# A change to a kernel

A Trainium2 kernel in raw Bass. Each change is traced through the code before it is run; then its result is given, and at the end why.

## The inputs

The reference program's inputs, by name, type and shape:

~~~text
x: float32 [1250, 512]
src: int32 [40000]
dst: int32 [40000]
edge_type_4: int32 [40000]
L0_gnn_self_W: float32 [512, 512]
L0_gnn_self_b: float32 [512]
L0_gnn_rel_W: float32 [4, 512, 512]
L0_gnn_rel_b: float32 [4, 512]
L0_gnn_ln1_w: float32 [512]
L0_gnn_ln1_b: float32 [512]
L0_gnn_W1: float32 [512, 1024]
L0_gnn_b1: float32 [1024]
L0_gnn_W2: float32 [1024, 512]
L0_gnn_b2: float32 [512]
L0_gnn_ln2_w: float32 [512]
L0_gnn_ln2_b: float32 [512]
L0_mix_Wq: float32 [512, 512]
L0_mix_bq: float32 [512]
L0_mix_Wk: float32 [512, 512]
L0_mix_bk: float32 [512]
L0_mix_Wv: float32 [512, 512]
L0_mix_bv: float32 [512]
L0_mix_Wp: float32 [512, 512]
L0_mix_bp: float32 [512]
L0_ffn_w_gate: float32 [1408, 512]
L0_ffn_w_up: float32 [1408, 512]
L0_ffn_w_down: float32 [512, 1408]
~~~

## The kernel

This version passes the check below. Parts that the changes do not touch are left out, as marked.

~~~python
from contextlib import ExitStack
import numpy as np
import concourse.bass as bass
from concourse import mybir
F32, F32R, F16, I32 = mybir.dt.float32, mybir.dt.float32r, mybir.dt.float16, mybir.dt.int32
ALU, ACT, AX = mybir.AluOpType, mybir.ActivationFunctionType, mybir.AxisListType
EPS = 1e-5
N, D, E, R, HEADS = 1250, 512, 40000, 4, 8
P = 128
T, NT = 10, 125
C = D // P
DH = D // HEADS
FF1, FFN = 2 * D, 1408
K1, KF = FF1 // P, FFN // P
GROUPS_PER_TILE, GW = 4, 32
# ... lines 16 to 18 left out
ROUND, HALF = 10, 5
# ... lines 20 to 24 left out
def program(nc, a, out):
# ... lines 26 to 28 left out
    with top:
        def sem(name):
            return top.enter_context(nc.semaphore(name))
        def tensors(stack):
            return lambda name, shape, dt=F32: stack.enter_context(nc.sbuf_tensor(name, shape, dt))
        bank = [top.enter_context(nc.psum_tensor(f"bank{i}", [P, 512], F32)) for i in range(8)]
        sb = tensors(top)
# ... lines 36 to 38 left out
        st = ExitStack()
        sb = tensors(st)
        ctxbd = sb("ctxbd", [P, 4, P])
        ksumbd = sb("ksumbd", [P, 4, P])
        st.close()
        sb = tensors(top)
# ... lines 45 to 52 left out
        st = ExitStack()
        sb = tensors(st)
        wrawA = [sb(f"wrawA{s}", [P, K1 * P]) for s in range(2)]
        tmpA = [sb(f"tmpA{s}", [P, CHW]) for s in range(2)]
        at = sb("at", [P, CHW])
# ... lines 58 to 64 stand in the diff
        qs = sb("qs", [P, 5, KF])
        low = ExitStack()
        sb = tensors(low)
        xn = sb("xn", [NT, T, D])
        qT = sb("qT", [P, C, N])
        st = ExitStack()
        sb = tensors(st)
        wstage = sb("wstage", [P, 3, C, D])
        ei = sb("ei", [P, 3, EB, P], I32)
# ... lines 74 to 77 left out
        gbi = sb("gbi", [P, G + 1], I32)
        tni = sb("tni", [P, EB], I32)
        tn = sb("tn", [P, EB])
        tnr = sb("tnr", [P, EB])
        ga = sb("ga", [P, G + 1])
        gv = sb("gv", [P, EB, 2, G + 1])
# ... lines 84 to 107 stand in the diff
        idx = sb("idx", [P, 2, HALF], I32)
        gb = sb("gb", [P, G + 1])
        bounds = sb("bounds", [1, 2 * (G + 1)], I32)
# ... lines 111 to 117 stand in the diff
        zero16 = sb("zero16", [P, D], F16)
        one16 = sb("one16", [P, 2], F16)
        ones = sb("ones", [P, 2])
# ... lines 121 to 124 left out
        rdeg = sb("rdeg", [NT, 1])
        st6 = sb("st6", [NT, 6])
        mv = sb("mv", [NT, 2])
        sd = sb("sd", [NT, 1])
        rs = sb("rs", [NT, 1])
        st.close()
        st = ExitStack()
        sb = tensors(st)
# ... lines 133 to 135 left out
        sb = tensors(up)
# ... lines 137 to 142 left out
        sb = tensors(st)
# ... lines 144 to 146 left out
        st = ExitStack()
        sb = tensors(st)
# ... lines 149 to 151 left out
        sb = tensors(up)
# ... lines 153 to 163 left out
        sb = tensors(st)
        whD, wlD = [sb("whD0", [P, KF * P], F32R)], [sb("wlD0", [P, KF * P], F32R)]
        outTD = sb("outTD", [P, N])
        whD.append(sb("whD1", [P, KF * P], F32R))
        wlD.append(sb("wlD1", [P, KF * P], F32R))
        wrawD = [wrawD0, sb("wrawD1", [P, KF * P])]
        wqD = [wqD0, sb("wqD1", [P, KF * P])]
        st.close()
# ... lines 172 to 175 left out
        def S(name):
            if name not in s:
                s[name] = sem(name)
            return s[name]
# ... lines 180 to 186 stand in the diff
            var_ready=1, sd_ready=1, x1_ready=1, soft_step=6, tail_step=7)
        def cur(name, i, k=1):
            return PER_TILE[name] * (i + 1) + k
        def prev(name, i):
            return PER_TILE[name] * (i + 1)
        def start_credit(eng, names):
            for n in names:
                eng.sem_inc(S(n), PER_TILE[n])
        def transposes(dst_bank, src_of, n, rows, cols, width):
            for c in range(n):
                last = nc.tensor.transpose(dst_bank[0:cols, c * width:c * width + rows], src_of(c), ident[0:rows, 0:rows])
            return last
        def bview(b, n, w):
            return b[:, 0:n * w].rearrange("p (c w) -> p c w", c=n)
        TS, QK, SPS, AGG, CTX = bank[1], (bank[2], bank[3]), bank[4], bank[5], (bank[6], bank[7])
        TP = bank[0]
        SUMT = (TS, bank[3], TS, TS)
        CNT = bank[0][:, 504:505]
        DEG = bank[0][0:NT, 506:508]
        MARK = bank[0][:, 508:509]
        CREDIT = 4
        PASS_COUNTS = dict(loaded=0) | {k: CREDIT for k in ("whi", "wlo", "mm", "wT", "quant", "outT", "backT", "backed", "used")}
        class Pass:
# ... lines 210 to 226 left out
            def cur(self, what, u, k=None):
                m = self.per[what]
                return u * m + (self.base[what] + (m if k is None else k))
            def prev(self, what, u):
                return u * self.per[what] + self.base[what]
# ... lines 232 to 241 left out
        TB = (bank[6], bank[7])
        XB = bank[3:6]
        MB = ((bank[0], bank[1], bank[2]), (bank[3], bank[4], bank[5]))
# ... lines 245 to 249 left out
        def f32(v):
            return v.bitcast(F32)
# ... lines 252 to 262 left out
        def _(sp):
            xv = x.rearrange("(t p) f -> p t f", p=NT)
            for h in range(2):
                ts = slice(h * T // 2, (h + 1) * T // 2)
                sp.dma_start(xn[0:112, ts, :], xv[0:112, ts, :]).then_inc(S(f"x_loaded{h}"), 16)
                sp.dma_start(xn[112:NT, ts, :], xv[112:NT, ts, :]).then_inc(S(f"x_loaded{h}"), 16)
            sp.wait_ge(S("epad"), 1)
            full = (EB - 1) * P
            rest = E // P - full
            for n, v in enumerate((src, dst, typ)):
                sp.dma_start(ei[:, n, 0:EB - 1, :], v[0:full * P].rearrange("(b t e) -> t b e", t=P, e=P)).then_inc(S("edges_loaded"), 16)
                sp.dma_start(ei[0:rest, n, EB - 1, :], v[full * P:(full + rest) * P].rearrange("(t e) -> t e", e=P)).then_inc(S("edges_loaded"), 16)
                sp.dma_start(ei[rest:rest + 1, n, EB - 1, 0:E % P], v[(full + rest) * P:E].rearrange("(t e) -> t e", t=1)).then_inc(S("edges_loaded"), 16)
            for n, m in enumerate(("q", "k", "v")):
                sp.dma_start(wstage[:, n, :, :], a["L0_mix_W" + m].rearrange("(b p) f -> p b f", p=P)).then_inc(S(f"w{m}_loaded"), 16)
            for n, v in (("bq", "L0_mix_bq"), ("bk", "L0_mix_bk"), ("bv", "L0_mix_bv"),
                         ("self_b", "L0_gnn_self_b"), ("ln1_w", "L0_gnn_ln1_w"), ("ln1_b", "L0_gnn_ln1_b")):
                sp.dma_start(bcast[n][:, :], a[v].rearrange("(o f) -> o f", o=1).broadcast_to([NT, D])).then_inc(S("biases_loaded"), 16)
            for r in range(R):
                sp.dma_start(relb[r * GW:(r + 1) * GW, :], a["L0_gnn_rel_b"][r:r + 1, :].broadcast_to([GW, D])).then_inc(S("biases_loaded"), 16)
            sp.dma_start(selfW[:, :, :], a["L0_gnn_self_W"].rearrange("(c p) f -> p c f", p=P)).then_inc(S("selfW_loaded"), 16)
            sp.dma_start(b1c[:, :], a["L0_gnn_b1"].rearrange("(c p) -> p c", p=P), allow_slow_non_contiguous=True).then_inc(S("biases_loaded"), 16)
            for h in range(2):
                ts = slice(h * T // 2, (h + 1) * T // 2)
                sp.wait_ge(S("xlo_ready"), (h + 1) * T // 2)
                sp.wait_ge(S("xhi_ready"), (h + 1) * T // 2)
                sp.dma_start(xg.rearrange("(t p) f -> p t f", p=NT)[:, ts, :], xgst[:, ts, :]).then_inc(xg_stored[h], 16)
            sp.wait_ge(S("wT_ps"), 3 * C)
            sp.wait_ge(S("bound_int"), 1)
            sp.wait_ge(S("edge_out"), 2)
            sp.wait_ge(S("consts_vec"), N_CONSTS)
            for k in range(2):
                sp.wait_ge(xg_stored[k], 16)
            for r in range(R):
                sp.wait_ge(S("group_done"), cur("group_done", 0, r + 1))
                sp.dma_start(relW[:, r * C:(r + 1) * C, :], a["L0_gnn_rel_W"][r].rearrange("(c p) f -> p c f", p=P)).then_inc(S("relW_loaded"), 16)
            def load(p, u, sl):
                sp.wait_ge(p.s(p.raw_free, sl), p.prev(p.raw_free, u))
# ... lines 301 to 303 left out
                sp.dma_start(dst_ap, p.src(u, sl)).then_inc(p.s("loaded", sl), 16)
            def load_pass(p):
                with sp.Fori(0, p.U) as u:
                    for sl in range(2):
# ... lines 308 to 313 stand in the diff
            sp.wait_ge(S("pair_ready"), W1.U)
            for sl in range(2):
                load(WP, 0, sl)
            for sl in range(2):
                sp.wait_ge(W2.s("wlo", sl), W2.cur("wlo", W2.U - 1))
            sp.dma_start(yx[0:112, :, :], xv[0:112, :, :]).then_inc(S("x_again"), 16)
            sp.dma_start(yx[112:NT, :, :], xv[112:NT, :, :]).then_inc(S("x_again"), 16)
            for sl in range(2):
                sp.wait_ge(W2.s("mm", sl), W2.cur("mm", W2.U - 1))
            for n in bcast2:
                sp.dma_start(bcast2[n][:, :], row("L0_mix_bp" if n == "bp" else "L0_gnn_" + n)).then_inc(S("bias2_loaded"), 16)
# ... lines 325 to 328 left out
            for sl in range(2):
                sp.wait_ge(GU.s("mm", sl), GU.cur("mm", GU.U - 1))
# ... lines 331 to 335 left out
            for o in range(2 * WD.U):
                sp.wait_ge(WD.s("backed", o % 2), WD.cur("backed", o // 2))
                sp.dma_start(ov[0:112, :, o * P:(o + 1) * P], yx[0:112, :, o * P:(o + 1) * P]).then_inc(S("out_stored"), 16)
                sp.dma_start(ov[112:NT, :, o * P:(o + 1) * P], yx[112:NT, :, o * P:(o + 1) * P]).then_inc(S("out_stored"), 16)
            sp.wait_ge(S("out_stored"), 16 * 4 * WD.U)
        @block.gpsimd
        def _(pool):
# ... lines 343 to 349 left out
            nc.gpsimd.iota(gbi[:, 0:G], pattern=[[NT, T], [GW, 4]], base=0, channel_multiplier=0).then_inc(S("consts_iota"), 1)
            nc.gpsimd.memset(gbi[:, G:G + 1], N).then_inc(S("consts_iota"), 1)
            nc.gpsimd.iota(tni[:, :], pattern=[[P, EB]], base=0, channel_multiplier=1).then_inc(S("consts_iota"), 1)
            nc.gpsimd.iota(ikey[:, :], pattern=[[KEY, R], [1, GW]], base=0, channel_multiplier=0).then_inc(S("consts_iota"), 1)
            nc.gpsimd.iota(gmi[:, :, :], pattern=[[-1, 4], [0, GW]], base=0, channel_multiplier=1).then_inc(S("consts_iota"), 1)
# ... lines 355 to 377 left out
            with pool.Fori(0, W1.U) as u:
                for sl in range(2):
                    for ch, (n0, n1) in enumerate(CH):
                        g = (bass.ds(2 * u + sl, 1), slice(n0, n1))
                        pool.wait_ge(S("phi"), 6 * u + (3 * sl + ch + 1))
                        G_.tensor_tensor(gl[:, g[0], g[1]].rearrange("p o n -> p (o n)"), tmpA[(3 * sl + ch) % 2][:, 0:n1 - n0],
                                         f32(gh[:, g[0], g[1]]).rearrange("p o n -> p (o n)"), ALU.subtract).then_inc(S("plo"), 1)
            pool.wait_ge(S("b2_loaded"), 16)
            pool.wait_ge(S("x1c_ps"), T)
            for t in range(T):
                G_.tensor_tensor(xn[:, t, :], xn[:, t, :], b2[:, :], ALU.add).then_inc(S("b2_added"), 1)
            for pr in range(C):
                pool.wait_ge(S("attn_hi"), pr + 1)
                G_.tensor_tensor(x1l[:, pr, :], qT[:, pr, :], f32(x1h[:, pr, :]), ALU.subtract).then_inc(S("attn_lo"), 1)
            pool.wait_ge(S("bias2_loaded"), 48)
            G_.tensor_tensor(bcast2["bp"][:, :], bcast2["bp"][:, :], bcast2["ln2_b"][:, :], ALU.add).then_inc(S("bias_sum"), 1)
            pool.wait_ge(S("bias_sum"), 1)
            def quantised(p, u, sl):
                pool.wait_ge(S("quant_step"), quant_at(p, u, sl, QSTEPS))
                w, wq = p.raw[sl][:, 0:p.K * P], p.q[sl][:, 0:p.K * P]
                G_.tensor_tensor(wq, wq, w, ALU.add).then_inc(p.s("quant", sl), 1)
            for t in range(T):
                pool.wait_ge(S("ln2_scaled"), t + 1)
                G_.tensor_tensor(xn[:, t, :], xn[:, t, :], bcast2["bp"][:, :], ALU.add).then_inc(S("ln2_ready"), 1)
            quantised(GU, 0, 0)
            quantised(GU, 0, 1)
            def gateup(u, last):
# ... lines 405 to 409 left out
                for ch, (n0, n1) in enumerate(CH):
                    pool.wait_ge(S("sil"), 3 * u + (ch + 1))
                    G_.tensor_tensor(hl[:, bass.ds(u, 1), n0:n1].rearrange("p o n -> p (o n)"), sg[ch][:, 0:n1 - n0],
                                     f32(hh[:, bass.ds(u, 1), n0:n1]).rearrange("p o n -> p (o n)"), ALU.subtract).then_inc(S("plo"), 1)
# ... lines 414 to 421 left out
        def _(act):
            start_credit(act, ["xs_ready", "xT_ready", "q_exp", "k_exp", "qT_saved", "S_saved", "ST_saved", "sd_ready"])
            pass_credit(act, ["whi", "outT", "used"])
            act.wait_ge(S("ln0_stats"), T + 1)
# ... lines 426 to 440 stand in the diff
                act.wait_ge(S("var_ready"), cur("var_ready", i))
                nc.scalar.activation(sd[:, :], mv[:, 1:2], ACT.Sqrt, bias=epsc[0:NT, 0:1]).then_inc(S("sd_ready"), 1)
            def tile(i, first):
                def save_S(j):
                    act.wait_ge(S("group_done"), cur("group_done", i, j + 1))
                    if j == 0:
                        act.wait_ge(S("cnt_ready"), prev("cnt_ready", i))
                    nc.scalar.copy(cntb[:, j:j + 1], CNT).then_inc(S("S_saved"), 1)
                    nc.scalar.activation(S_sb[:, j % 2, :], SPS[:, :], ACT.Copy, scale=1.0 / XSCALE).then_inc(S("S_saved"), 1)
                def save_ST(j):
                    act.wait_ge(S("ST_ps"), cur("ST_ps", i, j + 1))
                    nc.scalar.copy(ST[:, :, :, GW * j:GW * (j + 1)],
                                   SUMT[j][:, :].rearrange("p (c t d) -> p c t d", c=C, t=R)).then_inc(S("ST_saved"), 1)
                save_S(0)
# ... lines 455 to 460 stand in the diff
                save_ST(0)
                save_ST(1)
                if not first:
                    tail_sd(i - 1)
                save_S(2)
                act.wait_ge(S("q_shift"), cur("q_shift", i))
                nc.scalar.activation(qf[:, :], qf[:, :], ACT.Exp).then_inc(S("q_exp"), 1)
                act.wait_ge(S("k_shift"), cur("k_shift", i))
# ... lines 469 to 472 left out
                nc.scalar.copy(qT[:, :, bass.ds(i * NT, NT)], bview(TP, C, NT)).then_inc(S("qT_saved"), 1)
# ... lines 474 to 480 left out
            act.wait_ge(S("x1_ready"), cur("x1_ready", T - 1))
            act.wait_ge(S("ctx_bd_ready"), 1)
            act.wait_ge(S("rel_done"), cur("rel_done", T - 1))
            def weights_hi(p, u, sl):
                for ci, (k0, k1) in enumerate(p.chunks):
# ... lines 486 to 491 left out
                    if ci == 0:
                        act.wait_ge(p.s("mm", sl), p.prev("mm", u))
                    nc.scalar.copy(p.h[sl][:, k0 * P:k1 * P], source).then_inc(p.s("whi", sl), 1)
# ... lines 495 to 546 left out
            def attention_hi(u, sl):
# ... lines 548 to 551 left out
                nc.scalar.copy(x1h[:, 2 * u + sl, :], qT[:, 2 * u + sl, :]).then_inc(S("attn_hi"), 1)
# ... lines 553 to 558 left out
            def beside_chain(p, u, sl):
                if p is WP and (u, sl) == (0, 0):
                    act.wait_ge(S("ln2_rs"), 1)
                    for t in range(T):
                        nc.scalar.activation(xn[:, t, :], xn[:, t, :], ACT.Copy, scale=lnrs[:, t:t + 1]).then_inc(S("ln2_scaled"), 1)
            pair_operands(0)
            weights_hi(W1, 0, 0)
            for t in range(T):
                act.wait_ge(S("x1c_ps"), t + 1)
                nc.scalar.copy(x1h[:, :, t * NT:(t + 1) * NT], bview(XB[t % 3], C, NT)).then_inc(S("x1c_hi"), 1)
# ... lines 569 to 573 left out
            for t in range(T):
                act.wait_ge(S("n3c_ps"), t + 1)
                nc.scalar.copy(nh[:, :, t * NT:(t + 1) * NT], bview(XB[t % 3], C, NT)).then_inc(S("n3c_hi"), 1)
# ... lines 577 to 579 left out
        def _(pe):
            pe.sem_inc(S("attn_ps"), 3)
            start_credit(pe, ["xnT_ps", "q_ps", "k_ps", "v_ps", "self_ps", "qT_ps", "ctx_done", "group_done", "ST_ps", "rel_done"])
            pe.sem_inc(S("slots_used"), ROUND)
            pass_credit(pe, ["mm", "wT", "backT"])
            pe.wait_ge(S("consts_iota"), 1)
            def weights_T(n):
                pe.wait_ge(S(f"w{'qkv'[n]}_loaded"), 16)
                for c in range(C):
# ... lines 589 to 597 stand in the diff
            pe.wait_ge(S("bound_val"), N_BOUND)
            W2G = 2 * (G + 1)
# ... lines 600 to 605 stand in the diff
            for b in CTX:
# ... lines 607 to 612 stand in the diff
                for r in range(r0, r1):
                    for c in range(C):
                        nc.tensor.matmul(AGG[0:NT, :], ST[:, c, r, 0:NT], relW[:, r * C + c, :], start=r + c == 0, stop=False)
            def relation_biases(i):
                pe.wait_ge(S("A_ready"), cur("A_ready", i))
                av = A[:, :, :].rearrange("p g d -> p (g d)")[:, 0:NT]
                nc.tensor.matmul(AGG[0:NT, :], av, relb[:, :], start=False, stop=True)
                nc.tensor.matmul(DEG, av, ones[:, :], start=True, stop=True, skip_group_check=True).then_inc(S("rel_done"), 1)
            def tile(i, first):
                def neighbours(j):
                    lo = pe.value_load(bounds[0:1, bass.ds(i * 4 + j, 1)], min_val=0, max_val=ETILES)
                    hi = pe.value_load(bounds[0:1, bass.ds(i * 4 + (j + G + 1), 1)], min_val=0, max_val=ETILES)
                    pe.wait_ge(S("S_saved"), 2 * (i * 4 + j) + 8)
                    nc.tensor.matmul(SPS[:, :], zero16[:, 0:P], zero16[:, :], start=True, stop=False, skip_group_check=True)
# ... lines 627 to 633 stand in the diff
                    with pe.Fori(lo, hi, ROUND) as tb:
                        m = pe.snap(n, min_val=0, max_val=G * 33)
                        for h in range(2):
                            pe.wait_ge(S("oh_ready"), m * 2 + (h + 3))
                            for k in range(HALF):
                                slot = HALF * h + k
                                pe.wait_ge(gathered[slot], m * 16 + 16)
                                nc.tensor.matmul(SPS[:, :], oh[:, h, k, :], ring[:, slot, 0:D], start=False, stop=False, skip_group_check=True)
                                nc.tensor.matmul(SPS[:, :], oh[:, h, k, :], ring[:, slot, D:2 * D], start=False, stop=False, skip_group_check=True)
                                nc.tensor.matmul(CNT, oh[:, h, k, :], one16[:, 0:1], start=False, stop=False,
                                                 skip_group_check=True).then_inc(S("slots_used"), 1)
                        pe.reg_add(n, n, 1)
                    nc.tensor.matmul(MARK, zero16[:, 0:P], zero16[:, 0:1], start=False, stop=True,
                                     skip_group_check=True).then_inc(S("group_done"), 1)
# ... lines 648 to 657 stand in the diff
                neighbours(1)
                pe.wait_ge(S("S_saved"), 2 * (i * 4 + 1) + 10)
                pe.wait_ge(S("xs_ready"), cur("xs_ready", i))
# ... lines 661 to 687 stand in the diff
                    last = nc.tensor.matmul(CTX[pr // 2][:, 130 * (pr % 2):130 * (pr % 2) + 130], kf[:, pr * P:(pr + 1) * P], vf[:, pr, :],
                                            start=False, stop=True, skip_group_check=True)
                last.then_inc(S("ctx_done"), 1)
# ... lines 691 to 696 left out
            with pe.Fori(1, T) as i:
                pe.wait_ge(S("ST_saved"), prev("ST_saved", i))
# ... lines 699 to 702 left out
            def to_columns(name, ready, ch):
                t0 = 0 if ch == 0 else -(-CH[ch - 1][1] // NT)
                t1_ = -(-CH[ch][1] // NT)
                for t in range(t0, t1_):
# ... lines 707 to 710 left out
                    transposes(XB[t % 3], lambda c: xn[:, t, c * P:(c + 1) * P], C, NT, P, NT).then_inc(S(name + "_ps"), 1)
                for part in ("_hi", "_lo"):
                    pe.wait_ge(S(name + part), t1_)
            def weights_T2(p, u, sl, part, before=None):
# ... lines 715 to 719 left out
                for ci, (k0, k1) in list(enumerate(p.chunks))[2 * part:2 * part + 2]:
# ... lines 721 to 733 left out
                    last = transposes(TB[b % 2], lambda c: w[sl][:, (k0 + c) * P:(k0 + c + 1) * P], k1 - k0, P, P, P)
# ... lines 735 to 745 left out
            def products(p, u, sl, before=nothing, amid=nothing, after=nothing):
                for ch, (n0, n1) in enumerate(CH):
# ... lines 748 to 755 left out
                    for kc in range(p.K):
                        ws = slice(kc * P, (kc + 1) * P)
                        for wgt, mov in ((p.h, p.act[0]), (p.h, p.act[1]), (p.l, p.act[0])):
                            last = nc.tensor.matmul(MB[sl][ch][:, 0:w], wgt[sl][:, ws], mov[:, kc, n0:n1],
# ... lines 760 to 767 left out
            def back(p, u, sl, part, weights):
# ... lines 769 to 780 left out
                for q, (t0, t1_) in list(enumerate(BACK))[2 * part:2 * part + 2]:
                    for t in range(t0, t1_):
                        last = nc.tensor.transpose(TB[q % 2][0:NT, (t - t0) * P:(t - t0 + 1) * P],
# ... lines 784 to 817 left out
            def x1_tile_ready(t):
                pe.wait_ge(S("x1_ready"), cur("x1_ready", t))
                if t == 2:
                    pe.wait_ge(S("y_ready"), cur("y_ready", T - 1))
# ... lines 822 to 834 left out
            pe.wait_ge(S("v_biased"), cur("v_biased", T - 1))
# ... lines 836 to 839 left out
            run(GU, (WD, 0, 0), before_gu)
            chain(DOWN, {WD: before_wd})
# ... lines 842 to 848 stand in the diff
            dve.sem_inc(S("attn_full"), 1)
            dve.sem_inc(S("quant_step"), QSTEPS)
# ... lines 851 to 864 left out
            const(V.tensor_copy(gmask[:, :, :], gmi[:, :, :]))
            dve.wait_ge(S("consts_vec"), 7)
            for q in range(4):
                quad = gmask[GW * q:GW * (q + 1), :, :]
                last = V.tensor_scalar(quad, quad, float(GW * q), None, ALU.is_equal)
            const(last)
            dve.wait_ge(S("consts_mem"), 2)
            V.memset(bmask[0:DH, 0:DH], 1.0)
            const(V.memset(bmask[DH:P, DH:P], 1.0))
            V.memset(vf[:, :, P:130], 1.0)
            for t in range(T):
                if t % (T // 2) == 0:
                    dve.wait_ge(S(f"x_loaded{t // (T // 2)}"), 32)
                V.bn_stats(lnst[:, t, :], xn[:, t, :]).then_inc(S("ln0_stats"), 1)
            dve.wait_ge(S("ln0_stats"), T)
            for t in range(T):
                last = V.bn_aggr(lnmv[:, t, :], lnst[:, t, :])
            last.then_inc(S("ln0_stats"), 1)
            dve.wait_ge(S("edges_loaded"), 16 * 9)
            V.scalar_tensor_tensor(ekey[:, :, :], ei[:, 2, :, :], float(KEY), ei[:, 1, :, :], ALU.mult, ALU.add).then_inc(S("edge_prep"), 1)
# ... lines 885 to 894 left out
            bound(V.tensor_scalar(emin[:, :], emin[:, :], 1.0 - GW, None, ALU.add), False)
            bound(V.tensor_scalar(tnr[:, :], tn[:, :], -1.0, 400.0, ALU.mult, ALU.add))
            for b in range(EB):
                bound(V.tensor_scalar(ga[:, :], gb[:, :], emin[:, b:b + 1], None, ALU.is_ge))
                bound(V.scalar_tensor_tensor(ga[:, :], gb[:, :], emax[:, b:b + 1], ga[:, :], ALU.is_le, ALU.mult))
                bound(V.tensor_scalar(gv[:, b, 0, :], ga[:, :], tnr[:, b:b + 1], None, ALU.mult), False)
                bound(V.scalar_tensor_tensor(gv[:, b, 1, :], ga[:, :], tn[:, b:b + 1], ga[:, :], ALU.mult, ALU.add))
# ... lines 902 to 905 left out
            for t in range(T):
                V.tensor_scalar(xn[:, t, :], xn[:, t, :], lnmv[:, t, 0:1], lnrs[:, t:t + 1], ALU.subtract, ALU.mult).then_inc(S("xn_rows"), 1)
            dve.wait_ge(S("edge_T"), 1)
            V.tensor_copy(keyT[:, :], bank[4][:, 0:EB * P]).then_inc(S("edge_out"), 1)
            V.tensor_copy(srcT[:, :], bank[5][:, 0:EB * P]).then_inc(S("edge_out"), 1)
            dve.wait_ge(S("bound_T"), 1)
            V.reduce_max(gm[:, :], bank[6][0:2 * (G + 1), 0:EB * P], AX.X).then_inc(S("bound_max"), 1)
            dve.wait_ge(S("bound_T"), 2)
            V.tensor_scalar(gr[:, :], bank[7][0:1, 0:2 * (G + 1)], -1.0, 400.0, ALU.mult, ALU.add).then_inc(S("bound_row"), 1)
            dve.wait_ge(S("bound_row"), 1)
            V.tensor_scalar(bounds[:, 0:G + 1], gr[:, 0:G + 1], float(ETILES - 1), None, ALU.min)
            V.tensor_copy(bounds[:, G + 1:], bank[7][0:1, G + 1:2 * (G + 1)]).then_inc(S("bound_int"), 1)
            for t in range(T):
# ... lines 919 to 924 stand in the diff
                lo = dve.value_load(bounds[0:1, bass.ds(g, 1)], min_val=0, max_val=ETILES)
                hi = dve.value_load(bounds[0:1, bass.ds(g + (G + 1), 1)], min_val=0, max_val=ETILES)
                m = dve.snap(n, min_val=0, max_val=G * 33)
                dve.wait_ge(S("oh_ready"), m * 2 + 2)
                V.tensor_scalar(iotaG[:, :], iotaK[:, :], gb[:, bass.ds(g, 1)], None, ALU.add).then_inc(S("iotaG_ready"), 1)
                with dve.Fori(lo, hi, ROUND) as tb:
                    m = dve.snap(n, min_val=0, max_val=G * 33)
                    for h in range(2):
                        dve.wait_ge(S("slots_used"), m * ROUND + HALF * (h + 1))
                        dve.wait_ge(S("iotaG_ready"), g + 1)
                        V.tensor_tensor(oh[:, h, :, :], iotaG[:, :].rearrange("p (o c) -> p o c", o=1).broadcast_to([P, HALF, P]),
                                        keyT[:, bass.ds(tb + HALF * h, HALF)].rearrange("p (k o) -> p k o", o=1).broadcast_to([P, HALF, P]),
                                        ALU.is_equal).then_inc(S("oh_ready"), 1)
                    dve.reg_add(n, n, 1)
            dve.wait_ge(S("edge_out"), 2)
            dve.wait_ge(S("bound_int"), 1)
            for k in range(2):
                dve.wait_ge(xg_stored[k], 16)
            dve.wait_ge(S("wT_ps"), 3 * C)
            dve.wait_ge(S("biases_loaded"), 16 * 11)
            onehots(0)
            def heads(v):
                return v[:, :].rearrange("p (h e) -> p h e", h=HEADS)
            def over(v):
                return v[:, :].rearrange("p (h o) -> p h o", o=1).broadcast_to([NT, HEADS, DH])
            def tail(i):
                dve.wait_ge(S("rel_done"), cur("rel_done", i))
                V.tensor_scalar(rdeg[:, :], DEG[:, 0:1], 1.0, None, ALU.max).then_inc(S("tail_step"), 1)
# ... lines 953 to 972 stand in the diff
                    dve.wait_ge(S(name + "_ps"), cur(name + "_ps", i))
                    V.tensor_tensor(z[:, :], b[0:NT, :], bcast["b" + name][:, :], ALU.add).then_inc(S(name + "_biased"), 1)
# ... lines 975 to 977 left out
                    V.tensor_tensor(heads(z), heads(z), over(mx), ALU.subtract).then_inc(S(name + "_shift"), 1)
                def normed(name, z, sm, k):
# ... lines 980 to 984 left out
                    V.tensor_tensor(heads(z), heads(z), over(sm), ALU.mult).then_inc(S(name + "_soft"), 1)
                onehots(i * 4 + 1)
# ... lines 987 to 992 stand in the diff
                dve.wait_ge(S("ctx_done"), prev("ctx_done", i))
                shifted(QK[1], "k", kf, mxk, 2)
                normed("q", qf, smq, 3)
                normed("k", kf, smk, 5)
                onehots(i * 4 + 4)
                dve.wait_ge(S("v_ps"), cur("v_ps", i))
# ... lines 999 to 1004 stand in the diff
                dve.wait_ge(S("S_saved"), cur("S_saved", i, 8))
                V.transpose(cntT[:, :], cntb[:, :]).then_inc(S("cnt_ready"), 1)
                dve.wait_ge(S("cnt_ready"), cur("cnt_ready", i))
                V.tensor_tensor(A[:, :, :], gmask[:, :, :], cntT[:, :].rearrange("p (o d) -> p o d", o=1).broadcast_to([P, 4, GW]),
                                ALU.mult).then_inc(S("A_ready"), 1)
# ... lines 1010 to 1014 left out
            for pr in range(4):
                o = 130 * (pr % 2)
                V.tensor_tensor(ctxbd[:, pr, :], CTX[pr // 2][:, o:o + P], bmask[:, :], ALU.mult)
                last = V.tensor_scalar(ksumbd[:, pr, :], bmask[:, :], CTX[pr // 2][:, o + P:o + P + 1], None, ALU.mult)
            last.then_inc(S("ctx_bd_ready"), 1)
            def columns_lo(name, hi, lo, t):
                dve.wait_ge(S(name + "_hi"), t + 1)
                nodes = slice(t * NT, (t + 1) * NT)
                V.tensor_tensor(lo[:, :, nodes], bview(XB[t % 3], C, NT), f32(hi[:, :, nodes]), ALU.subtract).then_inc(S(name + "_lo"), 1)
            def weights_lo(p, u, sl):
                for ci, (k0, k1) in enumerate(p.chunks):
                    dve.wait_ge(p.s("whi", sl), p.cur("whi", u, ci + 1))
                    source = TB[tb_of(p, sl, ci)][:, 0:(k1 - k0) * P] if p.transposed else p.raw[sl][:, 0:p.K * P]
                    V.tensor_tensor(p.l[sl][:, k0 * P:k1 * P], source, f32(p.h[sl][:, k0 * P:k1 * P]), ALU.subtract).then_inc(p.s("wlo", sl), 1)
            def quantise(p, u, sl):
# ... lines 1030 to 1034 left out
                if not (isinstance(u, int) and u == 0):
                    dve.wait_ge(p.s("wT", sl), p.prev("wT", u))
# ... lines 1037 to 1040 left out
                V.tensor_scalar(qs[:, 1, 0:K], qs[:, 0, 0:K], 1.0 / P, EPS, ALU.mult, ALU.add).then_inc(step, 1)
                dve.wait_ge(step, at_step(2))
                for n, m in enumerate((0.5, -0.5, -1.0)):
                    V.tensor_scalar(qs[:, 2 + n, 0:K], qs[:, 1, 0:K], m, None, ALU.mult).then_inc(step, 1)
                dve.wait_ge(step, at_step(5))
                for k, g in groups:
                    last = V.tensor_scalar(wq[:, g], w[:, g], qs[:, 2, k:k + 1], None, ALU.is_gt)
                last.then_inc(step, 1)
                dve.wait_ge(step, at_step(6))
                for k, g in groups:
                    last = V.scalar_tensor_tensor(wq[:, g], w[:, g], qs[:, 3, k:k + 1], wq[:, g], ALU.is_lt, ALU.subtract)
                last.then_inc(step, 1)
                dve.wait_ge(step, at_step(7))
                for k, g in groups:
                    last = V.scalar_tensor_tensor(wq[:, g], wq[:, g], qs[:, 4, k:k + 1], w[:, g], ALU.mult, ALU.subtract)
# ... lines 1056 to 1196 left out
~~~

## The check

Each version is built for the chip and then run in the instruction-level simulator with its race detector on. The run must end, and the outputs must be finite and agree with the reference within bounds. A version can fail by a data race, a semaphore race, a deadlock, NaN or inf, wrong values, a read of memory that it has not written, or a refusal by the build. The simulator fills memory that was never written with NaN and refuses most reads of bytes that still belong to an earlier tile.

## Change 1, to the kernel above

~~~diff
--- before.py
+++ after.py
@@ -58,7 +58,9 @@
         b2 = sb("b2", [NT, D])
         st.close()
         st = ExitStack()
-        xgst = tensors(st)("xgst", [NT, T, 2 * D], F16)
+        sb = tensors(st)
+        wqkvl = [sb(f"wqkvl{c}", [P, 3, D], F32R) for c in range(C - 1)]
+        xs = sb("xs", [NT, D])
         st.close()
         sb = tensors(top)
         yx = sb("yx", [NT, T, D])
@@ -84,24 +86,27 @@
         gm = sb("gm", [2 * (G + 1), 1])
         gr = sb("gr", [1, 2 * (G + 1)])
         ikey = sb("ikey", [P, P], I32)
+        gmi = sb("gmi", [P, 4, GW], I32)
+        xgst = sb("xgst", [NT, T, 2 * D], F16)
         st.close()
         st = ExitStack()
         sb = tensors(st)
         ST = sb("ST", [P, C, R, P])
         S_sb = sb("S_sb", [P, 2, D])
         t1 = sb("t1", [NT, D])
-        y1 = sb("y1", [NT, D])
         qf = sb("qf", [NT, D])
         kf = sb("kf", [NT, D])
         relW = sb("relW", [P, R * C, D])
         vf = sb("vf", [NT, 4, 130])
-        wqkv = sb("wqkv", [P, C, 3, D])
+        ring = sb("ring", [P, ROUND, 2 * D], F16)
+        wqkvh = sb("wqkvh", [P, C, 3, D], F32R)
+        wqkvl.append(sb("wqkvl3", [P, 3, D], F32R))
         selfW = sb("selfW", [P, C, D])
-        ring = sb("ring", [P, ROUND, 2 * D], F16)
         bcast = {n: sb("b_" + n, [NT, D]) for n in ("bq", "bk", "bv", "self_b", "ln1_w", "ln1_b")}
         relb = sb("relb", [P, D])
-        xs = sb("xs", [NT, D])
         xT = sb("xT", [P, C, NT])
+        xTh = sb("xTh", [P, C, NT], F32R)
+        xTl = sb("xTl", [P, C, NT], F32R)
         oh = sb("oh", [P, 2, HALF, P], F16)
         keyT = sb("keyT", [P, EB * P])
         srcT = sb("srcT", [P, EB * P], I32)
@@ -111,7 +116,6 @@
         iotaK = sb("iotaK", [P, P])
         iotaG = sb("iotaG", [P, P])
         gmask = sb("gmask", [P, 4, GW])
-        gmi = sb("gmi", [P, 4, GW], I32)
         cntb = sb("cntb", [P, GW])
         cntT = sb("cntT", [P, GW])
         A = sb("A", [P, 4, GW])
@@ -180,7 +184,7 @@
         xg_stored = [S("xg_stored0"), S("xg_stored1")]
         gathered = [S(f"gathered{k}") for k in range(ROUND)]
         PER_TILE = dict(
-            xs_ready=1, xnT_ps=1, xT_ready=1, q_ps=1, k_ps=1, v_ps=1, self_ps=1,
+            xs_ready=1, xnT_ps=1, xT_ready=2, xTl_ready=1, q_ps=1, k_ps=1, v_ps=1, self_ps=1,
             q_biased=1, k_biased=1, v_biased=1, self_added=1, q_shift=1, k_shift=1, q_exp=1, k_exp=1,
             q_soft=1, k_soft=1, qT_ps=1, qT_saved=1, ctx_done=1,
             group_done=4, S_saved=8, ST_ps=4, ST_saved=4, cnt_ready=1, A_ready=1, rel_done=1, y_ready=1,
@@ -308,6 +312,8 @@
                         load(p, u, sl)
             def row(v):
                 return a[v].rearrange("(o f) -> o f", o=1).broadcast_to([NT, D])
+            sp.wait_ge(S("v_ps"), cur("v_ps", T - 1))
+            sp.wait_ge(S("rel_done"), cur("rel_done", T - 2))
             sp.dma_start(b2[:, :], row("L0_gnn_b2")).then_inc(S("b2_loaded"), 16)
             load_pass(W1)
             load_pass(W2)
@@ -426,15 +432,15 @@
             nc.scalar.activation(lnsd[:, :], lnmv[:, :, 1], ACT.Sqrt, bias=epsc[0:NT, 0:1]).then_inc(S("ln0_sd"), 1)
             def save_w(n, c):
                 act.wait_ge(S("wT_ps"), n * C + c + 1)
-                nc.scalar.copy(wqkv[:, c, n, :], bank[(n * C + c) % 4][:, :]).then_inc(S("wT_saved"), 1)
-            for n in range(2):
-                for c in range(C):
-                    save_w(n, c)
+                nc.scalar.copy(wqkvh[:, c, n, :], bank[(n * C + c) % 4][:, :]).then_inc(S("wT_saved"), 1)
+            for c in range(C):
+                save_w(0, c)
             for t in range(T):
                 act.wait_ge(S("xn_rows"), t + 1)
                 nc.scalar.activation(xgst[:, t, 0:D], xn[:, t, :], ACT.Identity, scale=XSCALE).then_inc(S("xhi_ready"), 1)
-            for c in range(C):
-                save_w(2, c)
+            for n in range(1, 3):
+                for c in range(C):
+                    save_w(n, c)
             def copy_rows(t):
                 nc.scalar.copy(xs[:, :], xn[:, bass.ds(t, 1), :].rearrange("p o f -> p (o f)")).then_inc(S("xs_ready"), 1)
             def tail_sd(i):
@@ -455,6 +461,8 @@
                 save_S(1)
                 act.wait_ge(S("xnT_ps"), cur("xnT_ps", i))
                 act.wait_ge(S("self_ps"), prev("self_ps", i))
+                act.wait_ge(S("v_ps"), prev("v_ps", i))
+                nc.scalar.copy(xTh[:, :, :], bview(TP, C, NT)).then_inc(S("xT_ready"), 1)
                 nc.scalar.copy(xT[:, :, :], bview(TP, C, NT)).then_inc(S("xT_ready"), 1)
                 if not first:
                     act.wait_ge(S("rel_done"), cur("rel_done", i - 1))
@@ -589,9 +597,9 @@
                     k = n * C + c
                     if k >= 4:
                         pe.wait_ge(S("wT_saved"), k - 3)
+                        pe.wait_ge(S("wTl_saved"), k - 3)
                     transposes(bank[k % 4], lambda b: wstage[:, n, b, c * P:(c + 1) * P], C, P, P, P).then_inc(S("wT_ps"), 1)
             weights_T(0)
-            weights_T(1)
             pe.wait_ge(S("edge_prep"), 2)
             transposes(bank[4], lambda b: ekey[:, b, :], EB, P, P, P)
             transposes(bank[5], lambda b: esrc[:, b, :], EB, P, P, P).then_inc(S("edge_T"), 1)
@@ -600,6 +608,7 @@
             transposes(bank[6], lambda b: gv[:, b, :, :].rearrange("p a g -> p (a g)"), EB, P, W2G, P).then_inc(S("bound_T"), 1)
             pe.wait_ge(S("bound_max"), 1)
             nc.tensor.transpose(bank[7][0:1, 0:W2G], gm[:, 0:1], ident[0:W2G, 0:W2G]).then_inc(S("bound_T"), 1)
+            weights_T(1)
             weights_T(2)
             pe.wait_ge(S("consts_vec"), N_CONSTS)
             pe.wait_ge(S("bound_int"), 1)
@@ -607,6 +616,7 @@
                 nc.tensor.matmul(b[:, :], zero16[:, 0:P], zero16[:, :], start=True, stop=True, skip_group_check=True)
             pe.wait_ge(S("edge_out"), 2)
             pe.wait_ge(S("wT_saved"), 3 * C)
+            pe.wait_ge(S("wTl_saved"), 3 * C)
             n = pe.alloc_register("agg_round")
             pe.reg_mov(n, 0)
             def relations(i, r0, r1):
@@ -627,7 +637,8 @@
                     if j == 0:
                         pe.wait_ge(S("qT_saved"), prev("qT_saved", i))
                     if j == 2:
-                        pe.wait_ge(S("xT_ready"), cur("xT_ready", i))
+                        pe.wait_ge(S("xT_ready"), cur("xT_ready", i, 2))
+                        pe.wait_ge(S("xTl_ready"), cur("xTl_ready", i))
                         if not first:
                             pe.wait_ge(S("y_ready"), cur("y_ready", i - 1))
                     nc.tensor.matmul(CNT, zero16[:, 0:P], zero16[:, 0:1], start=True, stop=False, skip_group_check=True)
@@ -648,10 +659,15 @@
                 def sums_T(j):
                     pe.wait_ge(S("S_saved"), 2 * (i * 4 + j) + 10)
                     transposes(SUMT[j], lambda c: S_sb[:, j % 2, c * P:(c + 1) * P], C, P, P, P).then_inc(S("ST_ps"), 1)
-                def project(b, w, name):
+                def project(b, n, name):
                     for c in range(C):
-                        last = nc.tensor.matmul(b[0:NT, :], xT[:, c, :], w(c), start=c == 0, stop=c == C - 1)
+                        for k, (xp, w) in enumerate(((xTh, wqkvh[:, c, n, :]), (xTl, wqkvh[:, c, n, :]), (xTh, wqkvl[c][:, n, :]))):
+                            last = nc.tensor.matmul(b[0:NT, :], xp[:, c, :], w, start=c + k == 0, stop=c == C - 1 and k == 2)
                     last.then_inc(S(name), 1)
+                def project_self(b):
+                    for c in range(C):
+                        last = nc.tensor.matmul(b[0:NT, :], xT[:, c, :], selfW[:, c, :], start=c == 0, stop=c == C - 1)
+                    last.then_inc(S("self_ps"), 1)
                 neighbours(0)
                 if not first:
                     relations(i - 1, 0, R // 2)
@@ -661,27 +677,29 @@
                 transposes(TP, lambda c: xs[:, c * P:(c + 1) * P], C, NT, P, NT).then_inc(S("xnT_ps"), 1)
                 if not first:
                     relations(i - 1, R // 2, R)
-                    pe.wait_ge(S("xT_ready"), cur("xT_ready", i))
+                    pe.wait_ge(S("xT_ready"), cur("xT_ready", i, 2))
+                    pe.wait_ge(S("xTl_ready"), cur("xTl_ready", i))
                     relation_biases(i - 1)
                 pe.wait_ge(S("ST_saved"), prev("ST_saved", i))
                 sums_T(0)
                 pe.wait_ge(S("self_added"), prev("self_added", i))
                 sums_T(1)
                 neighbours(2)
-                pe.wait_ge(S("xT_ready"), cur("xT_ready", i))
+                pe.wait_ge(S("xT_ready"), cur("xT_ready", i, 2))
+                pe.wait_ge(S("xTl_ready"), cur("xTl_ready", i))
                 pe.wait_ge(S("v_biased"), prev("v_biased", i))
-                project(QK[0], lambda c: wqkv[:, c, 0, :], "q_ps")
+                project(QK[0], 0, "q_ps")
                 pe.wait_ge(S("ST_saved"), cur("ST_saved", i, 2))
-                project(QK[1], lambda c: wqkv[:, c, 1, :], "k_ps")
+                project(QK[1], 1, "k_ps")
                 sums_T(2)
                 neighbours(3)
                 pe.wait_ge(S("q_biased"), cur("q_biased", i))
-                project(QK[0], lambda c: wqkv[:, c, 2, :], "v_ps")
+                project(QK[0], 2, "v_ps")
                 pe.wait_ge(S("q_soft"), cur("q_soft", i))
                 pe.wait_ge(S("S_saved"), 2 * (i * 4 + 3) + 10)
                 transposes(TP, lambda c: qf[:, c * P:(c + 1) * P], C, NT, P, NT).then_inc(S("qT_ps"), 1)
                 pe.wait_ge(S("k_biased"), cur("k_biased", i))
-                project(QK[1], lambda c: selfW[:, c, :], "self_ps")
+                project_self(QK[1])
                 pe.wait_ge(S("k_soft"), cur("k_soft", i))
                 pe.wait_ge(S("v_biased"), cur("v_biased", i))
                 for pr in range(4):
@@ -842,7 +860,7 @@
         @block.vector
         def _(dve):
             V = nc.vector
-            start_credit(dve, ["q_biased", "k_biased", "v_biased", "self_added", "q_shift", "k_shift", "q_soft", "k_soft",
+            start_credit(dve, ["xTl_ready", "q_biased", "k_biased", "v_biased", "self_added", "q_shift", "k_shift", "q_soft", "k_soft",
                                "cnt_ready", "A_ready", "y_ready", "var_ready", "x1_ready", "soft_step", "tail_step"])
             dve.sem_inc(S("oh_ready"), 2)
             dve.sem_inc(S("attn_nd"), 1)
@@ -919,6 +937,11 @@
                 dve.wait_ge(S("xhi_ready"), t + 1)
                 V.scalar_tensor_tensor(xgst[:, t, D:2 * D], xn[:, t, :], XSCALE, xgst[:, t, 0:D],
                                        ALU.mult, ALU.subtract).then_inc(S("xlo_ready"), 1)
+            for n in range(3):
+                for c in range(C):
+                    dve.wait_ge(S("wT_saved"), n * C + c + 1)
+                    V.tensor_tensor(wqkvl[c][:, n, :], bank[(n * C + c) % 4][:, :], f32(wqkvh[:, c, n, :]),
+                                    ALU.subtract).then_inc(S("wTl_saved"), 1)
             n = dve.alloc_register("onehot_round")
             dve.reg_mov(n, 0)
             def onehots(g):
@@ -953,20 +976,20 @@
                 dve.wait_ge(S("tail_step"), cur("tail_step", i, 2))
                 V.reciprocal(rdeg[:, :], rdeg[:, :]).then_inc(S("tail_step"), 1)
                 dve.wait_ge(S("tail_step"), cur("tail_step", i, 3))
-                V.scalar_tensor_tensor(y1[:, :], AGG[0:NT, :], rdeg[:, 0:1], t1[:, :], ALU.mult, ALU.add).then_inc(S("y_ready"), 1)
+                V.scalar_tensor_tensor(t1[:, :], AGG[0:NT, :], rdeg[:, 0:1], t1[:, :], ALU.mult, ALU.add).then_inc(S("y_ready"), 1)
                 dve.wait_ge(S("y_ready"), cur("y_ready", i))
-                V.bn_stats(st6[:, :], y1[:, :]).then_inc(S("tail_step"), 1)
+                V.bn_stats(st6[:, :], t1[:, :]).then_inc(S("tail_step"), 1)
                 dve.wait_ge(S("tail_step"), cur("tail_step", i, 4))
                 dve.sem_inc(S("dve_passed"), 1)
                 V.bn_aggr(mv[:, :], st6[:, :]).then_inc(S("var_ready"), 1)
                 dve.wait_ge(S("sd_ready"), cur("sd_ready", i))
                 V.reciprocal(rs[:, :], sd[:, :]).then_inc(S("tail_step"), 1)
                 dve.wait_ge(S("tail_step"), cur("tail_step", i, 5))
-                V.tensor_scalar(y1[:, :], y1[:, :], mv[:, 0:1], rs[:, 0:1], ALU.subtract, ALU.mult).then_inc(S("tail_step"), 1)
+                V.tensor_scalar(t1[:, :], t1[:, :], mv[:, 0:1], rs[:, 0:1], ALU.subtract, ALU.mult).then_inc(S("tail_step"), 1)
                 dve.wait_ge(S("tail_step"), cur("tail_step", i, 6))
-                V.tensor_tensor(y1[:, :], y1[:, :], bcast["ln1_w"][:, :], ALU.mult).then_inc(S("tail_step"), 1)
+                V.tensor_tensor(t1[:, :], t1[:, :], bcast["ln1_w"][:, :], ALU.mult).then_inc(S("tail_step"), 1)
                 dve.wait_ge(S("tail_step"), cur("tail_step", i, 7))
-                V.tensor_tensor(xn[:, bass.ds(i, 1), :].rearrange("p o f -> p (o f)"), y1[:, :], bcast["ln1_b"][:, :],
+                V.tensor_tensor(xn[:, bass.ds(i, 1), :].rearrange("p o f -> p (o f)"), t1[:, :], bcast["ln1_b"][:, :],
                                 ALU.add).then_inc(S("x1_ready"), 1)
             def tile(i, first):
                 def shifted(b, name, z, mx, k):
@@ -987,6 +1010,9 @@
                 onehots(i * 4 + 2)
                 if not first:
                     tail(i - 1)
+                dve.wait_ge(S("v_ps"), prev("v_ps", i))
+                dve.wait_ge(S("xT_ready"), cur("xT_ready", i, 1))
+                V.tensor_tensor(xTl[:, :, :], bview(TP, C, NT), f32(xTh[:, :, :]), ALU.subtract).then_inc(S("xTl_ready"), 1)
                 onehots(i * 4 + 3)
                 dve.wait_ge(S("qT_ps"), prev("qT_ps", i))
                 shifted(QK[0], "q", qf, mxq, 1)
@@ -999,6 +1025,8 @@
                 V.tensor_tensor(vf[:, :, 0:P], QK[0][0:NT, :].rearrange("p (a b) -> p a b", a=4),
                                 bcast["bv"][:, :].rearrange("p (a b) -> p a b", a=4), ALU.add).then_inc(S("v_biased"), 1)
                 dve.wait_ge(S("self_ps"), cur("self_ps", i))
+                if not first:
+                    dve.wait_ge(S("x1_ready"), cur("x1_ready", i - 1))
                 V.tensor_tensor(t1[:, :], QK[1][0:NT, :], bcast["self_b"][:, :], ALU.add).then_inc(S("self_added"), 1)
                 dve.wait_ge(S("self_added"), cur("self_added", i))
                 V.tensor_tensor(t1[:, :], t1[:, :], xn[:, bass.ds(i, 1), :].rearrange("p o f -> p (o f)"), ALU.add).then_inc(S("tail_step"), 1)
~~~

### Trace

1. The hunks in order.
 - `xgst` leaves the region it shared with `wrawA` and `yx`. `wqkvl0..2` and `xs` take its place.
 - `gmi` and `xgst` join the setup stack after `ikey`.
 - The loop stack loses `y1`; `ring` moves behind `vf`; `wqkvh`, `wqkvl3`, `xTh` and `xTl` are new.
 - `xT_ready` becomes 2 per tile, and `xTl_ready` is new.
 - SP gains two waits before the `b2` load.
 - ACT saves weights into `wqkvh` in a new order and writes `xTh` before `xT`.
 - PE waits on `wTl_saved`, moves `weights_T(1)`, and projects in three passes.
 - DVE writes `wqkvl` and `xTl`, uses `t1` for `y1`, and waits on `x1_ready` before reusing `t1`.

2. Former `xgst` region. `wqkvl0..2` take 3 x 3 x 512 x 4 = 18432 bytes and `xs` takes 2048, so 20480 in all. That equals the old `xgst` (10 x 1024 x 2) and `yx` (10 x 512 x 4), so the region does not grow. Can `wrawA` or `b2` overwrite `wqkvl` while PE still reads it? SP now has `sp.wait_ge(S("v_ps"), cur("v_ps", T - 1))` before both loads. The v projection is the last reader of `wqkvl`, so that closes. The transpose that reads `xs` comes earlier in each PE tile, and `yx` is loaded later still.

3. Weight transposes: is there a cycle? PE issues k=0..3 without a wait on `wT_saved` or `wTl_saved`, then the edge and bound transposes, then k=4 with `wT_saved >= 1` and `wTl_saved >= 1`. ACT saves k=0..3, then writes the ten `xgst` high halves, which need `xn_rows` from DVE. DVE produces `xn_rows`, then needs `edge_T` and `bound_T`, which PE issues before k=4. It then writes the low halves and reaches `wTl_saved`. For k=11 the waits are 8 and 8, and both producers are ahead of it. There is no cycle; moving `weights_T(1)` behind the bound transposes keeps it open.

4. Banks 0 to 3: do ACT and DVE read one bank together? The DVE subtraction waits for `wT_saved >= n * C + c + 1`, so it follows ACT's copy of that bank. PE's rewrite waits on both counts. By the Trainium skill's page on PSUM, engines must be kept apart by bank and quadrant; these waits do so.

5. TP per tile. ACT reads TP into `xTh` (first increment), then into `xT` (second). DVE waits only for `cur("xT_ready", i, 1)`, and credit 2 makes that 3 at tile 0 and 21 at tile 9. DVE can therefore read bank 0 for `xTl` while ACT still reads it for `xT`. The printed lines put nothing between those two reads. The PSUM page says read against read on one bank and quadrant also collides, so on the chip this is an exposure. Whether the check's detector objects to two reads is not settled by the code; both reads leave the bytes unchanged. PE's next write to bank 0, the clear of CNT for j=2, waits for both `xT_ready` and `xTl_ready`.

6. `t1` in place of `y1`. The final read of `t1` in `tail(i - 1)` increments `x1_ready`, and the `self_added` write waits for `cur("x1_ready", i - 1)`. `tail(i - 1)` comes earlier in DVE order, after `onehots(i * 4 + 2)`, so there is no deadlock. The in-place operations have `tail_step` or `y_ready` waits between them.

7. `xTh` and `xTl` reuse. ACT and DVE wait for `prev("v_ps", i)` before overwriting, and v is the last product that reads them. `project_self` reads `xT`, whose rewrite waits for `self_ps`. The three products per chunk give one start at c+k=0 and one stop at c=3, k=2.

8. Setup stack and loop stack. Both open after `qT`, one closing before the other opens, so they share a base; offsets are counted from it. From E=40000, `rest` must be nonnegative and the last block must hold the remaining edges, giving EB=3 (rest = 312 - 256 = 56). Printed sizes up to `xgst`: `wstage` 24576, `ei` 4608, `gbi` 164, `tni`, `tn` and `tnr` 36, `ga` 164, `gv` 984, `gm` 4, `gr` 328, `ikey` 512, `gmi` 512. The sum is 31888. Four left-out lines add to it; `ekey` and `esrc` at 1536 each, if they stand there, give about 34960. So `xgst` runs from about 34960 to 55440, and on printed sizes alone it already ends at 52368.

9. Loop stack: `ST` 8192, `S_sb` 4096, `t1`, `qf` and `kf` 2048 each, ending at 18432; `relW` 32768, to 51200; `vf` 4 x 130 x 4 = 2080, to 53280; `ring` to 73760. So `xgst` covers part of `relW`, all or part of `vf`, and perhaps the start of `ring`. `relW` is loaded after `sp.wait_ge(xg_stored[k], 16)`. The gathers read the stored `xg`; their waits are in left-out lines.

10. `vf`: who writes its bytes before the first read? `V.memset(vf[:, :, P:130], 1.0)` stands in DVE's prologue, before the first `bn_stats`. Later only `vf[:, :, 0:P]` is printed as rewritten per tile. Before the change `vf` stood at 53248 and the setup stack ended near 34500, so the ones survived. Now block 0's ones lie at 51200 + 512 = 51712 and block 1's at 52232, both below even the minimal end 52368; with the estimated base all four blocks are covered. With that base, 51712 is byte 16752 of `xgst`, in the high half of row t=8; blocks 2 and 3 fall in the low half.

11. Order of those writes: ACT writes `xgst` only after `ln0_stats >= T + 1` and `xn_rows`, which DVE issues after the memset. The ones are therefore overwritten every time, not raced. No printed line sets them again; `xg_stored` protects only later writers.

12. Consequence: PE multiplies `kf` by `vf[:, pr, :]`, all 130 columns. Column 128 should give the sum of k; it now multiplies by pairs of fp16 bit patterns read as fp32. `ksumbd` takes exactly that column, `CTX[pr // 2][:, o + P:o + P + 1]`, so the attention normaliser is wrong in each overwritten block. The bytes were written, so they are not the NaN fill.

13. Weighing: the lost ones are certain on every schedule; the bank 0 overlap of step 5 is only possible. The likely result is finite values far from the reference. Alternatives are overflow from a tiny normaliser, or a refusal because `vf` reads bytes last written as `xgst`. The forecast is wrong values.

Verdict before the run: it gives wrong values (chance of passing: 6 in 100).

### Result

The version failed with a data race.

~~~text
PsumBankConflict: PSUM bank conflict (core 0): DVE READ(bank0) and the earlier Activation READ(bank0) both use PSUM bank 0, partitions 0-31, and nothing orders them: the earlier instruction is Activation instruction #30 and engine DVE is only synchronized with Activation instructions through #29.
Prior Instruction I-617 : ACT TensorCopy out=[dt.float32@xT_set:[[500, 128], [1, 500]]] in=[dt.float32@bank0_set:[[512, 128], [1, 500]]]  update:S[xT_ready]++1
Current Instruction I-4624 : DVE TensorTensor wait:S[xT_ready]>=3 out=[dt.float32r@xTl_set:[[500, 128], [1, 500]]] in=[dt.float32@bank0_set:[[512, 128], [1, 500]], dt.float32@xTh_set:[[500, 128], [1, 500]]] op=AluOpType.subtract  update:S[xTl_ready]++1
~~~

## Trying a fix

Step 5 found it: `I-4624` waits for `xT_ready` at 3, which covers Activation #29, the `xTh` copy, but not #30, `I-617`. The wait must count both. Step 10's lost `vf` ones and a `tail`/`xTl_ready` cycle are mended too.

~~~diff
--- before.py
+++ after.py
@@ -890,5 +890,4 @@
             V.memset(bmask[0:DH, 0:DH], 1.0)
             const(V.memset(bmask[DH:P, DH:P], 1.0))
-            V.memset(vf[:, :, P:130], 1.0)
             for t in range(T):
                 if t % (T // 2) == 0:
@@ -966,4 +965,5 @@
             dve.wait_ge(S("wT_ps"), 3 * C)
             dve.wait_ge(S("biases_loaded"), 16 * 11)
+            V.memset(vf[:, :, P:130], 1.0)
             onehots(0)
             def heads(v):
@@ -1009,9 +1009,9 @@
                 onehots(i * 4 + 1)
                 onehots(i * 4 + 2)
+                dve.wait_ge(S("v_ps"), prev("v_ps", i))
+                dve.wait_ge(S("xT_ready"), cur("xT_ready", i, 2))
+                V.tensor_tensor(xTl[:, :, :], bview(TP, C, NT), f32(xTh[:, :, :]), ALU.subtract).then_inc(S("xTl_ready"), 1)
                 if not first:
                     tail(i - 1)
-                dve.wait_ge(S("v_ps"), prev("v_ps", i))
-                dve.wait_ge(S("xT_ready"), cur("xT_ready", i, 1))
-                V.tensor_tensor(xTl[:, :, :], bview(TP, C, NT), f32(xTh[:, :, :]), ALU.subtract).then_inc(S("xTl_ready"), 1)
                 onehots(i * 4 + 3)
                 dve.wait_ge(S("qT_ps"), prev("qT_ps", i))
~~~

Waiting for 4 at tile 0 orders both bank 0 reads. From tile 1, `tail(i - 1)` needed `rel_done`, while `relation_biases(i - 1)` needed `xTl_ready`; writing `xTl` before the tail opens that cycle. The `vf` ones now follow both `xg_stored` waits and precede `v_biased`. No count or space changes. The remaining risk is an unseen overlap of `ring` or another wait in left-out lines, so a pass is more likely than not. Chance of passing: 77 in 100.

The patched version passed the check.

The run confirms that the patched version gets past the bank 0 report and agrees with the reference; it was not run on a chip. The patch cures the fault. It gives up any overlap of DVE's subtraction with ACT's copy into `xT`, and puts `tail(i - 1)` behind `xTl`. The moved memset and the opened cycle were not tested alone. "No count or space changes" is false of the wait, whose count rises by 1.

## Why change 1 failed

Before the change ACT's one copy into `xT` was the only printed read of the transposed tile, and PE waited for it before writing bank 0 again.

The deciding rule is in the message and in the Trainium skill's PSUM page, which agree: two engines that use one bank and quadrant with nothing to order them conflict, reads against reads included. On the chip an overlap raises `PSUM_COLLISION` and colliding reads mostly return wrong data, so a run on the chip can give wrong values.

The trace in hindsight. Step 5 found the pair and the value 3, then left it open: "Whether the check's detector objects to two reads is not settled by the code". The PSUM page it cited names ScalarE-read with VectorE-read as a collision, and the check lists a race detector. "both reads leave the bytes unchanged" does not matter to a bank conflict.

Step 13 then called the overlap "only possible". The missing order is in the program itself, from tile 0, while wrong outputs are compared only at the end. A data race should have ranked first.

Step 5 also misnames PE's next write to bank 0: from tile 1 it is DEG in `relation_biases(i - 1)`, under the same two waits. Following that write shows the cycle that the trace missed. From tile 1, PE waits for `xTl_ready` of tile i before `relation_biases(i - 1)`, which raises `rel_done` of tile i - 1. DVE reaches the `xTl` write only after `tail(i - 1)`, which waits for that `rel_done`. Step 6 looked for a deadlock only over `t1`. Step 13 weighs no deadlock, yet with this cycle the run could not have ended, so its forecast of wrong values would have failed even without the race.

Steps 8 to 12 recount correctly on the printed sizes, with an estimated base. The lost ones in `vf` are likely a real second fault. The race stopped the run before either this fault or the cycle could show, and the patched version mends both.

To carry over. When a change makes a second engine access a PSUM bank, check that waits order it against each of the other engine's accesses to the same bank and quadrant; a wait that counts the first of two reads does not cover the second. Two reads there by different engines, with nothing to order them, are a conflict like any other. Then follow each new wait back through the producer's program order, since a cycle can lie there.
